# A change to a kernel

A Trainium2 kernel in raw Bass. Each change is traced through the code before it is run; then its result is given, and at the end why.

## The inputs

The reference program's inputs, by name, type and shape:

~~~text
x: float32 [6250, 128]
src: int32 [206250]
dst: int32 [206250]
L0_gnn_W1: float32 [128, 128]
L0_gnn_b1: float32 [128]
L0_gnn_W2: float32 [256, 128]
L0_gnn_b2: float32 [128]
L0_gnn_W3: float32 [128, 128]
L0_gnn_b3: float32 [128]
L1_gnn_we_dst: float32 [128]
L1_gnn_we_src: float32 [128]
L1_gnn_be: float32 []
L1_gnn_w_proj: float32 [128, 128]
L1_gnn_b_proj: float32 [128]
L1_gnn_w1: float32 [256, 128]
L1_gnn_b1: float32 [128]
L1_gnn_w2: float32 [128, 128]
L1_gnn_b2: float32 [128]
L1_gnn_gamma: float32 [128]
L1_gnn_beta: float32 [128]
~~~

## The kernel

This version passes the check below. Parts that the changes do not touch are left out, as marked.

~~~python
import concourse.bass as bass
from concourse import mybir
from contextlib import ExitStack
N = 6250
E = 206250
F = 128
T = 128
TILES = -(-E // T)
PASS = 52
PASSES = TILES // PASS
GT = 4
GROUPS = PASS // GT
SC = PASS // 2
HC = SC // 2
HALVES = 2 * PASSES
QG = -(-SC // GT)
AHEAD = 4
# ... lines 18 to 22 left out
COLS = TILES // ROWS
CH = 512
CHUNKS = N // CH
SB = CH // 128
STEPS = CHUNKS + 1
# ... lines 28 to 34 stand in the diff
SLOPE = 0.01
# ... lines 36 to 41 stand in the diff
          w1, bb1, w2, bb2, gamma, beta, out):
    fp32, bf16, i32 = mybir.dt.float32, mybir.dt.bfloat16, mybir.dt.int32
    ALU, ACT = mybir.AluOpType, mybir.ActivationFunctionType
    ds = bass.ds
    nc.disable_value_cache = True
    p_tab = nc.dram_tensor("p_tab", (NP, F), fp32, kind="Internal").ap()
    q_tab = nc.dram_tensor("q_tab", (NP, F), fp32, kind="Internal").ap()
    x1_tab = nc.dram_tensor("x1_tab", (NP, TAB), fp32, kind="Internal").ap()
    meta = nc.dram_tensor("meta", (5, TILES * T), bf16, kind="Internal").ap()
    ld_d = nc.dram_tensor("ld_d", (1, NP), fp32, kind="Internal").ap()
# ... lines 52 to 55 left out
    with ctx:
        def sb(name, shape, dt=fp32):
            return ctx.enter_context(nc.sbuf_tensor(name, shape, dt))
        def sem(name):
            return ctx.enter_context(nc.semaphore(name))
        iota_2 = sb("iota_2", [128, 128, 2])
        iota_w = iota_2[:, :, 0]
        ident, iota_n, ones = sb("ident", [128, 128]), sb("iota_n", [128, 128]), sb("ones", [128, 128])
        W1s, W2s, Wpq, W3s = sb("W1s", [128, 128]), sb("W2s", [128, 2, 128]), sb("Wpq", [128, 2, 128]), sb("W3s", [128, 128])
        wprojs, w1s, w2s = sb("wprojs", [128, 128]), sb("w1s", [128, 2, 128]), sb("w2s", [128, 128])
# ... lines 66 to 73 stand in the diff
        base = rows[64:65, :].bitcast(i32)
        blk = rows[32:33, :]
        res = rows[96:97, :]
        X = sb("X", [128, BLOCKS, TAB])
        accT = sb("accT", [128, NP])
        G = sb("G", [128, PASS, TAB])
        ZW = 21760
        Z = sb("Z", [128, ZW])
# ... lines 82 to 88 stand in the diff
            for s in shape:
                n *= s
            words = n if dt != bf16 else n // 2
            assert top[0] + words <= ZW
            part = Z[:, top[0]:top[0] + words]
            top[0] += words
            assert top[0] <= ZW, top[0]
            if dt != fp32:
                part = part.bitcast(dt)
            if len(shape) == 2:
                part = part.rearrange("p (a b) -> p a b", a=shape[0])
            if len(shape) == 3:
                part = part.rearrange("p (a b c) -> p a b c", a=shape[0], b=shape[1])
            return part
# ... lines 103 to 113 left out
        OH = [z([CH]) for _ in range(3)]
        M1 = [z([CH]) for _ in range(3)]
        S = [z([CH]) for _ in range(3)]
        STs = [z([CH]) for _ in range(3)]
        EOH = [z([GT, 128]) for _ in range(3)]
        top[0] = 0
        cacc = z([NP])
        H = cacc
        z2 = top[0]
        near = z([2, SC * T], bf16)
# ... lines 124 to 131 stand in the diff
        ldB = z([128])
        lw_b = EW[AHEAD - 1].rearrange("p a b -> p (a b)")[:, 0:LW]
        mts = [z([3, T], bf16) for _ in range(2)]
        fw, bk, mM, low, lg = (z([T]) for _ in range(5))
        dif, exd = z([T + 1]), z([T + 1])
        top[0] = z4
        LW3 = z([TILES, 3], bf16)
# ... lines 139 to 151 stand in the diff
        carry = sb("carry", [128, 1])
        evr = sb("evr", [128, 2, 2, SC])
        bank = [ctx.enter_context(nc.psum_tensor(f"bank{i}", [128, 512], fp32)) for i in range(8)]
        weights_in, first_in, src_in, dst_in, base_in = (sem(n) for n in ("weights_in", "first_in", "src_in", "dst_in", "base_in"))
        x_in = [sem(f"x_in{i}") for i in range(len(X_TURNS))]
        consts, pads, prep, ident_ok, wsub_ok = sem("consts"), sem("pads"), sem("prep"), sem("ident_ok"), sem("wsub_ok")
        wproj_ok = sem("wproj_ok")
        w1_tr, w1_cp, fold_mm, fold_ok = sem("w1_tr"), sem("w1_cp"), sem("fold_mm"), sem("fold_ok")
        xt_tr, xt_cp, pq_mm, pq_ev = (sem(n) for n in ("xt_tr", "xt_cp", "pq_mm", "pq_ev"))
        pq_out = [sem(f"pq_out{i}") for i in range(4)]
        meta_out, cont_out, list_tr, list_ev = sem("meta_out"), sem("cont_out"), sem("list_tr"), sem("list_ev")
        landed = [sem(f"landed{g}") for g in range(GROUPS)]
        win_in = [sem(f"win_in{g}") for g in range(GROUPS)]
# ... lines 165 to 173 stand in the diff
        rows_landed = [sem(f"rows_landed{i}") for i in range(4)]
        x1_back = sem("x1_back")
        ld_put, lw_ok, near_in = [sem(f"ld_put{i}") for i in range(2)], sem("lw_ok"), [sem(f"near_in{i}") for i in range(2)]
        sq2_a, oh2_ok, z_ld, z_mm, low_ok, lg_ok, sc_ok, last_tr, run_ok, run_tr, cr, dif_ok, exp_ok, ev_tr, ev_ok = (sem(n) for n in (
            "sq2_a", "oh2_ok", "z_ld", "z_mm", "low_ok", "lg_ok", "sc_ok", "last_tr", "run_ok", "run_tr", "cr", "dif_ok", "exp_ok", "ev_tr", "ev_ok"))
# ... lines 179 to 188 stand in the diff
                eng.wait_ge(s, n)
        def settle(eng, name):
            eng.sem_inc(turns[name], 1)
        def over(eng, full, stages, width=None, tail=None):
            lag = max(k for k, _ in stages)
            first = 4
            def step(h, p, static):
                for k, f in stages:
                    if static and not 0 <= h - k <= full:
                        continue
                    f(h - k, (p - k) % 2, tail if static and h - k == full else width)
            for h in range(first):
                step(h, h % 2, True)
            assert lag <= first and full % 2 == 0
            with eng.Fori(first // 2, full // 2) as i:
                step(i * 2, 0, False)
                step(i * 2 + 1, 1, False)
            for h in range(full, full + 1 + lag):
                step(h, h % 2, True)
        def in_turn(n, stages):
            for step in range(n + max(k for k, _ in stages)):
                for k, f in stages:
                    if 0 <= step - k < n:
                        f(step - k)
        def groups(stages):
            in_turn(K0, [(k, lambda n, f=f: f(n, n % GROUPS)) for k, f in stages])
# ... lines 215 to 219 left out
        def bases(engine, t, n):
            _, got = nc.values_load_multi_w_load_instructions(base[0:1, ds(t, n)], engines=(engine,), min_val=0, max_val=NP - 128,
                                                             skip_runtime_bounds_check_because="a destination is a node, so below N")
            return got
        def load_x(eng, turn):
            for h in X_TURNS[turn]:
                if h < CHUNKS:
                    eng.dma_start(X[:, h * SB:(h + 1) * SB, 0:F], x[h * CH:(h + 1) * CH, :].rearrange("(p b) f -> p b f", b=SB)).then_inc(x_in[turn], 16)
                else:
                    eng.dma_start(X[0:LP, SB * CHUNKS:BLOCKS, 0:F], x[CHUNKS * CH:N - LR, :].rearrange("(p b) f -> p b f", b=SB)).then_inc(x_in[turn], 16)
                    eng.dma_start(X[LP:LP + 1, SB * CHUNKS:SB * CHUNKS + LR, 0:F], x[N - LR:N, :].rearrange("(p b) f -> p b f", b=LR)).then_inc(x_in[turn], 16)
        def x_ready(eng, h):
            for turn, steps in enumerate(X_TURNS):
                if h in steps:
                    eng.wait_ge(x_in[turn], 16 * (len(steps) + (CHUNKS in steps)))
        def lists_out(eng, ks):
# ... lines 236 to 244 stand in the diff
            return a.rearrange("f (b q) -> f q b", b=SB)
        def places(s):
            return LWd[:, s, :].rearrange("p (j m) -> p j m", m=SP3 + 3)[:, :, 0:3]
        def tiles_of(c):
            return c * LW, min(TILES, (c + 1) * LW)
# ... lines 250 to 253 left out
        def _(sp):
# ... lines 255 to 277 left out
            def spread(i, half):
                a, b = ((0, 7), (7, GROUPS))[half]
                after(sp, scan_ok, (i - 1) * GROUPS + b)
                for k in range(2):
                    sp.dma_start(bc[:, k, a * CH:b * CH],
                                 meta[k:k + 1, ds(i * (PASS * T) + a * CH, (b - a) * CH)].broadcast_to([128, (b - a) * CH])).then_inc(bc_in[half], 16)
            for k in range(K0):
                i, g = divmod(k, GROUPS)
# ... lines 286 to 288 left out
                if k == GROUPS:
                    with nc.allow_non_contiguous_dma(reason="one number for each tile"):
# ... lines 291 to 308 stand in the diff
                sp.dma_start(near[:, s, :], meta[4:5, ds(q * (SC * T), SC * T)].broadcast_to([128, SC * T])).then_inc(near_in[s], 16)
                after(sp, dif_ok, q - 1)
                sp.dma_start(mts[s][0:SC], meta[1:4, ds(q * (SC * T), SC * T)].rearrange("k (t e) -> t k e", e=T)).then_inc(meta_in[s], 16)
# ... lines 312 to 314 left out
            for h in range(STEPS):
                sp.dma_start(X[:, h * SB:(h + 1) * SB, 0:F], x1_tab[h * CH:(h + 1) * CH, 0:F].rearrange("(p b) f -> p b f", b=SB)).then_inc(x1_back, 16)
            sp.wait_ge(sum_ok, TILES)
            sp.dma_start(den_d[:, :], cacc[127:128, 0:N]).then_inc(den_out, 16)
            sp.wait_ge(den_out, 16)
            sp.dma_start(dens[0:RP, :], den_d[0, :].rearrange("(p c) -> p c", p=RP)).then_inc(den_in, 16)
            sp.wait_ge(inv_ok, 1)
# ... lines 322 to 338 stand in the diff
            end = (COLS - 1) * whole
            nc.gpsimd.memset(ident[:, :], 0.0).then_inc(turns["pool"], 1)
            pool.wait_ge(turns["pool"], 1)
            nc.gpsimd.affine_select(out=ident[:, :], in_=ident[:, :], compare_op=ALU.not_equal, fill=1.0, base=0,
# ... lines 343 to 345 left out
            pool.dma_start(S0[0:ROWS - 1, COLS - 1, :], src[end:(TILES - 1) * T].rearrange("(p e) -> p e", e=T)).then_inc(src_in, 16)
# ... lines 347 to 371 left out
            for p in range(4):
                pool.wait_ge(pq_out[p], 32 * len(range(p, STEPS, 4)))
            def gather(to, of, t):
                return pool.indirect_dma_start(to, None, of, bass.IndirectOffsetOnAxis(ap=srcT[:, t:t + 1], axis=0))
            for k in range(PASSES * GROUPS):
                g = k % GROUPS
                after(pool, x_mm, k - GROUPS + 1)
                for j in range(GT):
                    gather(G[:, g * GT + j, 0:F], q_tab[:, :], k * GT + j).then_inc(landed[g], 16)
# ... lines 381 to 398 stand in the diff
                    gather(ring(q * SC + j), x1_tab[:, :], q * SC + j).then_inc(rows_landed[q % 4], 16)
        @block.scalar
        def _(act):
            for to, of in ((W1s[:, :], W1[:, :]), (W2s[:, :, :], W2.rearrange("(a k) n -> k a n", a=2)),
                           (brow[:, 0, :], b2.rearrange("(a n) -> a n", a=1).broadcast_to([128, 128]))):
                act.dma_start(to, of).then_inc(first_in, 16)
            with nc.allow_non_contiguous_dma(reason="a vector"):
                act.dma_start(B1, b1.rearrange("(n a) -> n a", a=1)).then_inc(first_in, 16)
# ... lines 407 to 422 left out
            in_turn(STEPS, [(0, x_evacs)])
            act.dma_start(W3s[:, :], W3[:, :]).then_inc(weights_in, 16)
            for to, of in ((wprojs[0:127, :], w_proj[1:128, :]),
                           (wprojs[127:128, :], b_proj.rearrange("(a n) -> a n", a=1)), (wproj0[:, :], w_proj[0:1, :].broadcast_to([128, 128])),
                           (w1s[:, :, :], w1.rearrange("(a k) n -> k a n", a=2)), (w2s[:, :], w2[:, :]),
                           (wsrc_row[:, :], we_src.rearrange("(a n) -> a n", a=1).broadcast_to([128, 128]))):
# ... lines 429 to 435 stand in the diff
            keep_list(endT, 2)
            act.wait_ge(prep, 6)
# ... lines 438 to 444 stand in the diff
                    act.wait_ge(bc_in[g // 7], k // GROUPS * 32 + 32)
                nc.scalar.activation(SQ[k % 3], bc[:, 0, g * CH:(g + 1) * CH], ACT.Square, bias=neg_p).then_inc(dist_ok, 1)
            def one_hot(k, g):
                act.wait_ge(dist_ok, k + 1)
                nc.scalar.activation(OH[k % 3], SQ[k % 3], ACT.Relu, bias=ones[:, 0:1], scale=-1.0).then_inc(oh_ok, 1)
            def relu(k, g):
# ... lines 451 to 453 left out
                nc.scalar.activation(M1[k % 3], bank[k % 2][:, :], ACT.Relu).then_inc(relu_ok, 1)
            def evac(k, g):
                if k + 3 >= K0:
                    act.wait_ge(o_mm, k - 2)
                act.wait_ge(s_tr, k + 1)
# ... lines 459 to 485 stand in the diff
                    act.wait_ge(near_in[s], (q - s) * 8 + 16)
                after(act, oh2_ok, i)
                nc.scalar.activation(SQ2, near[:, s, c * HC * T:(c + 1) * HC * T], ACT.Square, bias=neg_p).then_inc(sq2_a, 1)
            def near_hot(q, s, c):
                act.wait_ge(sq2_a, 2 * q + c + 1)
                after(act, z_ld, 2 * (q - 1) + c + 1)
                nc.scalar.activation(OH2[c], SQ2, ACT.Relu, bias=ones[:, 0:1], scale=-1.0).then_inc(oh2_ok, 1)
# ... lines 493 to 551 left out
            def relu1(c, p, w):
                act.wait_ge(h1_mm, c + 1)
                after(act, h2_mm, c - 1)
                nc.scalar.activation(h1[p][:, 0:w], bank[2 + p][:, 0:w], ACT.Relu, bias=BB1).then_inc(h1_ok, 1)
            def relu2(c, p, w):
                act.wait_ge(h2_mm, c + 1)
                settle(act, "act")
                nc.scalar.activation(H[:, ds(c * CH, w)], bank[4 + p][:, 0:w], ACT.Relu, bias=BB2).then_inc(h2_ok, 1)
            over(act, CHUNKS, [(0, spread_inv), (1, expo), (2, relu1), (3, relu2)], width=CH, tail=N - CHUNKS * CH)
# ... lines 561 to 573 stand in the diff
            pe.wait_ge(first_in, 64)
            nc.tensor.transpose(bank[6][:, 0:128], W1s[:, :], ident[:, :]).then_inc(w1_tr, 1)
# ... lines 576 to 578 left out
            nc.tensor.matmul(bank[6][:, 256:512], B1.broadcast_to([128, 128]), wpq, start=True, stop=True)
            nc.tensor.matmul(bank[7][:, 0:256], W1T, wpq, start=True, stop=True).then_inc(fold_mm, 1)
            def tr_x(h):
                x_ready(pe, h)
                after(pe, xt_cp, h - 1)
                for b in range(SB):
                    last = nc.tensor.transpose(bank[h % 2][:, b * 128:(b + 1) * 128], X[:, h * SB + b, 0:F], ident[:, :])
                last.then_inc(xt_tr, 1)
            def mm_pq(h):
# ... lines 588 to 591 left out
                for b in range(SB):
                    last = nc.tensor.matmul(bank[2 + h % 2 * 2 + b // 2][:, b % 2 * 256:(b % 2 + 1) * 256], xTs[h % 2][:, b * 128:(b + 1) * 128],
                                            Wf, start=True, stop=True)
                last.then_inc(pq_mm, 1)
            def tr_list(of, n, need):
                pe.wait_ge(prep, need)
                for c in range(COLS):
# ... lines 599 to 601 left out
                    nc.tensor.transpose(bank[6 + u % 2][:, c % 4 * ROWS:(c % 4 + 1) * ROWS], of[0:ROWS, c, :],
                                        ident[0:ROWS, 0:ROWS]).then_inc(list_tr, 1)
# ... lines 604 to 606 left out
                    tr_list(srcF, 0, 1)
            in_turn(STEPS, [(0, tr_x), (1, mm_pqs)])
# ... lines 609 to 615 stand in the diff
                pe.wait_ge(landed[g], i * 64 + 64)
                pe.wait_ge(win_in[g], i * 64 + 64)
                pe.wait_ge(oh_ok, k + 1)
                for j in range(GT):
                    o = bank[k % 2][:, j * 128:(j + 1) * 128]
                    nc.tensor.matmul(o, G[:, g * GT + j, 0:F], ident[:, :], start=True, stop=False, is_transpose=True)
                    last = nc.tensor.matmul(o, Pwin[:, g * GT + j, :], OH[k % 3][:, j * 128:(j + 1) * 128], start=False, stop=True)
                last.then_inc(x_mm, 1)
# ... lines 624 to 627 left out
            def tr_s(k, g):
# ... lines 629 to 631 left out
                for j in range(GT):
                    last = nc.tensor.transpose(bank[4 + k % 2][:, j * 128:(j + 1) * 128], S[k % 3][:, j * 128:(j + 1) * 128], ident[:, :])
                last.then_inc(s_tr, 1)
            def pick(k, g):
# ... lines 636 to 638 left out
                for j in range(GT):
                    last = nc.tensor.matmul(bank[6 + k % 2][:, j * 128:(j + 1) * 128], STs[k % 3][:, j * 128:(j + 1) * 128],
# ... lines 641 to 665 stand in the diff
                if c == 0:
                    pe.wait_ge(base_rows, 2)
                    pe.wait_ge(ldB_in, 16)
                    pe.wait_ge(x1t_ok, STEPS)
                after(pe, lw3_ok, c - 1)
                nc.tensor.matmul(blks[0:BLOCKS, 0:b - a], ones[32:33, 0:BLOCKS], blk[:, a:b], start=True, stop=True)
                nc.tensor.matmul(ress[:, 0:b - a], ones[96:97, :], res[:, a:b], start=True, stop=True).then_inc(blk_mm, 1)
            def pick_windows(c):
                a, b = tiles_of(c)
                _, _, low_w, high_w = chunk_banks(c)
# ... lines 676 to 678 left out
            def dst_logit(q, s, j):
# ... lines 680 to 683 left out
                done = nc.tensor.matmul(bank[4 + s][0:SP3, 0:T], LWd[:, s, j * SP3:(j + 1) * SP3], OH2[j // HC][:, j % HC * T:(j % HC + 1) * T],
# ... lines 685 to 707 left out
            def sums(n):
# ... lines 709 to 711 left out
                for j, t in enumerate(tiles_in(n)):
                    last = nc.tensor.matmul(bank[n % 4][:, j * 128:(j + 1) * 128], ring(t)[:, 1:F + 1], EW[n % (AHEAD + 1)][:, j, :], start=True, stop=True)
# ... lines 714 to 755 left out
            def mm_h1(c, p, w):
# ... lines 757 to 759 left out
                nc.tensor.matmul(bank[2 + p][:, 0:w], w1s[:, 1, :], accT[:, ds(c * CH, w)], start=False, stop=True).then_inc(h1_mm, 1)
            def mm_h2(c, p, w):
                pe.wait_ge(h1_ok, c + 1)
                after(pe, h2_ok, c - 1)
                nc.tensor.matmul(bank[4 + p][:, 0:w], w2s[:, :], h1[p][:, 0:w], start=True, stop=True).then_inc(h2_mm, 1)
            pe.wait_ge(sum_ok, TILES)
# ... lines 766 to 778 stand in the diff
            done = [0]
            def chain(ins):
                done[0] += 1
                ins.then_inc(turns["dve"], 1)
                dve.wait_ge(turns["dve"], done[0])
            R = slice(0, ROWS)
# ... lines 785 to 794 left out
            bias = brow[:, :, :].rearrange("p a n -> p (a n)")
# ... lines 796 to 835 left out
            def scan(k, g):
# ... lines 837 to 840 left out
            def ends(*tiles):
                def f(k, g):
                    for j in tiles:
                        made = v.tensor_scalar(EOH[k % 3][:, j, :], iota_w, endT[:, k * GT + j:k * GT + j + 1], None, ALU.is_equal)
                    if j == GT - 1:
                        made.then_inc(eoh_ok, 1)
                return f
            def add_up(j):
                def f(k, g):
                    if j == 0:
                        at[0] = bases(mybir.EngineType.DVE, k * GT, GT)
                        dve.wait_ge(o_mm, k + 1)
                    win = accT[:, ds(at[0][j], 128)]
# ... lines 854 to 910 stand in the diff
                dve.wait_ge(low_ok, q + 1)
# ... lines 912 to 916 left out
                v.tensor_tensor_scan(out=fw[0:SC, :], data0=starts, data1=lg[0:SC, :], initial=NEG, op0=ALU.add, op1=ALU.max).then_inc(sc_ok, 1)
                v.tensor_tensor_scan(out=bk[0:SC, ::-1], data0=finishes[:, ::-1], data1=lg[0:SC, ::-1], initial=NEG, op0=ALU.add, op1=ALU.max).then_inc(sc_ok, 1)
# ... lines 919 to 947 left out
            def split_windows(c):
                a, b = tiles_of(c)
                _, ress, low_w, high_w = (x[:, 0:b - a] for x in chunk_banks(c))
# ... lines 951 to 961 left out
            def weigh(n, j):
# ... lines 963 to 966 left out
                made = v.tensor_scalar(EW[n % (AHEAD + 1)][:, j, :], iota_w, relT[:, t:t + 1], evr[:, q % 2, 0, t % SC:t % SC + 1], ALU.is_equal, ALU.mult)
                if t + 1 == tiles_in(n).stop:
                    made.then_inc(ew_ok, 1)
            def sum_up(n, j, at):
# ... lines 971 to 973 left out
                win = cacc[:, ds(at, 128)]
                after(dve, sum_ok, t)
                v.scalar_tensor_tensor(out=win, in0=win, scalar=evr[:, n // QG % 2, 1, t % SC:t % SC + 1], in1=bank[n % 4][:, j * 128:(j + 1) * 128],
                                       op0=ALU.mult, op1=ALU.add).then_inc(sum_ok, 1)
# ... lines 978 to 984 stand in the diff
                for step in steps:
# ... lines 986 to 990 left out
            for n in range(HALVES * QG):
# ... lines 992 to 994 left out
                made = n + AHEAD
# ... lines 996 to 1016 left out
            def signs(c, p, w):
# ... lines 1018 to 1020 left out
                v.tensor_scalar(mn[p][:, 0:w], Y[p][:, 0:w], 0.0, None, ALU.min).then_inc(mm_ok, 1)
            def elu(c, p, w):
# ... lines 1023 to 1025 left out
                v.scalar_tensor_tensor(out=ctxb[p][:, 0:w], in0=ex[p][:, 0:w], scalar=-1.0, in1=mx[p][:, 0:w], op0=ALU.add, op1=ALU.add).then_inc(ctx_ok, 1)
            def col_stats(c, p, w):
# ... lines 1028 to 1034 stand in the diff
            over(dve, CHUNKS, [(0, ratio), (0, signs), (1, elu), (4, col_stats)], width=CH, tail=N - CHUNKS * CH)
            dve.wait_ge(bn_ok, CHUNKS + 1)
            v.bn_aggr(bnmv[:, :], bnst[:, :, :].rearrange("p a b -> p (a b)")).then_inc(aff_ok, 2)
            dve.wait_ge(aff_ok, 3)
            v.reciprocal(scl[:, :], scl[:, :]).then_inc(aff_ok, 1)
            dve.wait_ge(aff_ok, 4)
            v.tensor_tensor(scl[:, :], scl[:, :], GAM, ALU.mult).then_inc(aff_ok, 1)
            dve.wait_ge(aff_ok, 5)
# ... lines 1043 to 1057 stand in the diff
def kernel(**inputs):
    import numpy as _np
# ... lines 1060 to 1072 left out
~~~

## The check

Each version is built for the chip and then run in the instruction-level simulator with its race detector on. The run must end, and the outputs must be finite and agree with the reference within bounds. A version can fail by a data race, a semaphore race, a deadlock, NaN or inf, wrong values, a read of memory that it has not written, or a refusal by the build. The simulator fills memory that was never written with NaN and refuses most reads of bytes that still belong to an earlier tile. The race detector takes semaphore waits and drains, with what follows from them, as order. Queue order serves between TensorE's matmuls and transposes, except in the row-tile case below; on another engine it does not order a compute instruction's write after an earlier compute instruction's read, whatever the distance. It also counts as data races, when nothing orders them, two engines on one PSUM bank and 32-partition quadrant, reads included; two matmuls from different row tiles of one tiling mode into one bank and quadrant; and two Pool instructions in which different Q7 cores both read or both write the same 16 partitions, the cores being counted from each operand's start partition. A wait on an engine's compute instruction covers its earlier compute instructions. Most reads of SBUF or PSUM bytes last written under another tensor's name are refused, padding included.

## Change 1, to the kernel above

~~~diff
--- before.py
+++ after.py
@@ -28,7 +28,6 @@
 BLOCKS = SB * STEPS
 NP = BLOCKS * 128
 LP, LR = divmod(N - CHUNKS * CH, SB)
-EVEN, ODD = (STEPS + 1) // 2, STEPS // 2
 RP = 125
 TAB = 132
 EPS = 1e-5
@@ -36,6 +35,8 @@
 NEG = -1.0e38
 X_TURNS = ((0, 1), (2, 4), (6, 8, 10), (3, 5, 7), (9, 11, 12))
 K0 = PASSES * GROUPS
+BATCHES = ((0, 2), (3, 5), (6, 8), (9, 10), (11, 12))
+NBANKS, NSTG, NLAG = 6, 6, 4
 assert TILES == PASS * PASSES == ROWS * COLS and PASS == GT * GROUPS
 assert CHUNKS % 2 == 0 and LP > 0 and LR > 0 and N % RP == 0
 def build(nc, x, src, dst, W1, b1, W2, b2, W3, b3, we_dst, we_src, be, w_proj, b_proj,
@@ -66,8 +67,8 @@
         brow = sb("brow", [128, 2, 128])
         wsrc_row = sb("wsrc_row", [128, 128])
         wproj0 = sb("wproj0", [128, 128])
-        cols = sb("cols", [128, 10])
-        B1, B3, BB1, BB2, GAM, BET, WDST, BE, neg_p, pos_p = (cols[:, i:i + 1] for i in range(10))
+        cols = sb("cols", [128, 11])
+        B1, B3, BB1, BB2, GAM, BET, WDST, BE, neg_p, pos_p, WSRC = (cols[:, i:i + 1] for i in range(11))
         srcT, relT, endT = sb("srcT", [128, TILES], i32), sb("relT", [128, TILES]), sb("endT", [128, TILES])
         rows = sb("rows", [128, TILES])
         cont = rows[0:1, :]
@@ -82,7 +83,8 @@
         stats = sb("stats", [128, BLOCKS, 6])
         mean, var, rstd, nmr, tmp = (sb(n, [128, BLOCKS]) for n in ("mean", "var", "rstd", "nmr", "tmp"))
         bnst, bnmv = sb("bnst", [128, CHUNKS + 1, 6]), sb("bnmv", [128, 2])
-        scl, shf, eps = sb("scl", [128, 1]), sb("shf", [128, 1]), sb("eps", [128, 1])
+        scl, shf, eps, wsum = (sb(n, [128, 1]) for n in ("scl", "shf", "eps", "wsum"))
+        xw, lsd = sb("xw", [128, BLOCKS]), sb("lsd", [128, BLOCKS])
         top = [0]
         def z(shape, dt=fp32):
             n = 1
@@ -124,8 +126,8 @@
         SQ2 = z([HC * T], bf16)
         OH2 = [z([HC * T], bf16) for _ in range(2)]
         z4 = top[0]
-        nrm = [z([SB, 128]) for _ in range(2)]
-        lrows = [z([SB * 2, 128]) for _ in range(2)]
+        more_stg = [z([CH]) for _ in range(NSTG - 2)]
+        lrows = [z([CH]) for _ in range(2)]
         LWd = z([2, SC * (SP3 + 3)], bf16)
         z3 = [z([T]) for _ in range(2)]
         EW = [z([GT, 128]) for _ in range(AHEAD)]
@@ -139,13 +141,12 @@
         EW.append(z([GT, 128]))
         top[0] = z2
         rec, Y, mn, mx, ex, ctxb, h1 = ([z([CH]) for _ in range(2)] for _ in range(7))
-        outs = [z([SB, 128]) for _ in range(2)]
+        outs = [z([SB, 128]) for _ in range(2)] + [r.rearrange("p (a b) -> p a b", a=SB) for r in rec]
         inv = z([N])[0:1, :]
         contS = sb("contS", [128, COLS])
         dens = sb("dens", [128, N // RP])
-        stg = [sb(f"stg{i}", [128, CH]) for i in range(2)]
-        lrow = [lrows[p].rearrange("p a b -> p (a b)")[0:1, 0:CH] for p in range(2)]
-        lprod = [lrows[p][:, SB:2 * SB, :] for p in range(2)]
+        stg = [sb(f"stg{i}", [128, CH])[:, :] for i in range(2)] + more_stg
+        lrow = [lrows[p][0:1, :] for p in range(2)]
         run = sb("run", [128, 2, SC + 1])
         sel = sb("sel", [128, SC])
         hot0, hot1, lw_f = (endT[:, i * LW:(i + 1) * LW] for i in range(3))
@@ -165,9 +166,9 @@
         bc_in = [sem(f"bc_in{i}") for i in range(2)]
         dist_ok, oh_ok, x_mm, relu_ok, v_mm, scan_ok, s_tr, st_ok, eoh_ok, o_mm, acc_ok = (sem(n) for n in (
             "dist_ok", "oh_ok", "x_mm", "relu_ok", "v_mm", "scan_ok", "s_tr", "st_ok", "eoh_ok", "o_mm", "acc_ok"))
-        n1_st, n1_tr, n1_add, n1_bn, stat_ok, sq_ok = (sem(n) for n in ("n1_st", "n1_tr", "n1_add", "n1_bn", "stat_ok", "sq_ok"))
-        sc1_ok, nm_ok, lp_ok, ls_ok, cp_ok, n1_t2, x1t_ok, ld_mm, ldb_ok, tab_out = (sem(n) for n in (
-            "sc1_ok", "nm_ok", "lp_ok", "ls_ok", "cp_ok", "n1_t2", "x1t_ok", "ld_mm", "ldb_ok", "tab_out"))
+        n1_st, n1_tr, n1_dots, n1_bn, n1_var, n1_sq, n1_sc, n1_nm, xw_ok = (sem(n) for n in (
+            "n1_st", "n1_tr", "n1_dots", "n1_bn", "n1_var", "n1_sq", "n1_sc", "n1_nm", "xw_ok"))
+        ls_ok, n1_t2, x1t_ok, ld_mm, ldb_ok, tab_out = (sem(n) for n in ("ls_ok", "n1_t2", "x1t_ok", "ld_mm", "ldb_ok", "tab_out"))
         cleared = sem("cleared")
         z3_ok, ldB_in, base_rows, blk_mm, hot_ok, win_mm, lw3_ok = (sem(n) for n in ("z3_ok", "ldB_in", "base_rows", "blk_mm", "hot_ok", "win_mm", "lw3_ok"))
         meta_in = [sem(f"meta_in{i}") for i in range(2)]
@@ -179,10 +180,10 @@
         ew_ok, t_mm, sum_ok = sem("ew_ok"), sem("t_mm"), sem("sum_ok")
         y_ok, c_mm, mm_ok, ex_ok, ctx_ok, h1_mm, h1_ok, h2_mm, h2_ok, bn_ok = (sem(n) for n in (
             "y_ok", "c_mm", "mm_ok", "ex_ok", "ctx_ok", "h1_mm", "h1_ok", "h2_mm", "h2_ok", "bn_ok"))
-        aff_ok, n2_st, n2_tr, n2_add, n2_bn, stat2_ok, sq2_ok, sc2_ok, nm2_ok = (sem(n) for n in (
-            "aff_ok", "n2_st", "n2_tr", "n2_add", "n2_bn", "stat2_ok", "sq2_ok", "sc2_ok", "nm2_ok"))
+        aff_ok, n2_st, n2_tr, n2_bn, n2_var, n2_sq, n2_sc, n2_nm = (sem(n) for n in (
+            "aff_ok", "n2_st", "n2_tr", "n2_bn", "n2_var", "n2_sq", "n2_sc", "n2_nm"))
         den_out, den_in, inv_ok, rec_ok = (sem(n) for n in ("den_out", "den_in", "inv_ok", "rec_ok"))
-        out_done = [sem(f"out_done{i}") for i in range(2)]
+        out_done = [sem(f"out_done{i}") for i in range(4)]
         turns = {e: sem(f"turns_{e}") for e in ("pool", "act", "dve", "dve_waits", "pe", "sp")}
         def after(eng, s, n):
             if not isinstance(n, int) or n > 0:
@@ -236,9 +237,11 @@
             for k in ks:
                 eng.dma_start(meta[k, :].rearrange("(c p e) -> p c e", p=ROWS, e=T), metaS[0:ROWS, k]).then_inc(meta_out, 16)
         def step_of(h):
-            return X[:, ds(h * SB, SB), 0:F]
-        def block_of(h, b):
-            return X[:, ds(h * SB + b, 1), 0:F].rearrange("p a b -> p (a b)")
+            return X[:, h * SB:(h + 1) * SB, 0:F]
+        def blocks(a):
+            return a.rearrange("p (b f) -> p b f", b=SB)
+        def one_of(a, b):
+            return a.rearrange("f (q b) -> f b q", b=SB)[:, b, :]
         def in_order(a):
             return a.rearrange("f (q b) -> f q b", b=SB)
         def by_block(a):
@@ -291,18 +294,17 @@
                         sp.dma_start(cont_d[0, :].rearrange("(c p) -> p c", p=ROWS), contS[0:ROWS, :]).then_inc(cont_out, 16)
                     sp.wait_ge(cont_out, 16)
                     sp.dma_start(cont, cont_d[:, :]).then_inc(cont_out, 16)
-            def store_tab(h, p, w):
-                sp.wait_ge(cp_ok, h + 1)
+            def store_tab(h):
+                sp.wait_ge(n1_nm, h + 1)
                 sp.wait_ge(ls_ok, h + 1)
-                settle(sp, "sp")
-                sp.dma_start(x1_tab[ds(h * CH, CH), :].rearrange("(p b) f -> p b f", b=SB), X[:, ds(h * SB, SB), :]).then_inc(tab_out, 16)
-            def store_ld(h, p, w):
+                sp.dma_start(x1_tab[h * CH:(h + 1) * CH, :].rearrange("(p b) f -> p b f", b=SB), X[:, h * SB:(h + 1) * SB, :]).then_inc(tab_out, 16)
+            def store_ld(h):
                 sp.wait_ge(ldb_ok, h + 1)
-                settle(sp, "sp")
-                sp.dma_start(ld_d[:, ds(h * CH, CH)], lrow[p]).then_inc(ld_put[p], 16)
-            over(sp, CHUNKS, [(0, store_tab), (1, store_ld)])
-            sp.wait_ge(ld_put[0], 16 * EVEN)
-            sp.wait_ge(ld_put[1], 16 * ODD)
+                sp.dma_start(ld_d[:, h * CH:(h + 1) * CH], lrow[h % 2]).then_inc(ld_put[h % 2], 16)
+            in_turn(STEPS, [(0, store_tab)])
+            in_turn(STEPS, [(0, store_ld)])
+            for p in range(2):
+                sp.wait_ge(ld_put[p], 16 * len(range(p, STEPS, 2)))
             sp.dma_start(ldB[0:BLOCKS, :], ld_d[0, :].rearrange("(b p) -> b p", p=128)).then_inc(ldB_in, 16)
             def load_group(q, s):
                 after(sp, sq2_a, 2 * (q - 1))
@@ -322,17 +324,17 @@
             sp.dma_start(inv_d[0, :].rearrange("(p c) -> p c", p=RP), dens[0:RP, :]).then_inc(den_out, 16)
             sp.wait_ge(den_out, 32)
             sp.dma_start(inv, inv_d[:, :]).then_inc(den_in, 16)
-            def store_out(h, p, w):
-                sp.wait_ge(nm2_ok, h + 1)
-                settle(sp, "sp")
-                if w:
-                    sp.dma_start(out[CHUNKS * CH:N - LR, :].rearrange("(p b) f -> p b f", b=SB), outs[p][0:LP]).then_inc(out_done[p], 16)
-                    sp.dma_start(out[N - LR:N, :].rearrange("(p b) f -> p b f", b=LR), outs[p][LP:LP + 1, 0:LR, :]).then_inc(out_done[p], 16)
+            def store_out(h):
+                sp.wait_ge(n2_nm, h + 1)
+                o = h % 4
+                if h == CHUNKS:
+                    sp.dma_start(out[CHUNKS * CH:N - LR, :].rearrange("(p b) f -> p b f", b=SB), outs[o][0:LP]).then_inc(out_done[o], 16)
+                    sp.dma_start(out[N - LR:N, :].rearrange("(p b) f -> p b f", b=LR), outs[o][LP:LP + 1, 0:LR, :]).then_inc(out_done[o], 16)
                 else:
-                    sp.dma_start(out[ds(h * CH, CH), :].rearrange("(p b) f -> p b f", b=SB), outs[p]).then_inc(out_done[p], 16)
-            over(sp, CHUNKS, [(0, store_out)], tail=1)
-            sp.wait_ge(out_done[0], 16 * (EVEN + 1))
-            sp.wait_ge(out_done[1], 16 * ODD)
+                    sp.dma_start(out[h * CH:(h + 1) * CH, :].rearrange("(p b) f -> p b f", b=SB), outs[o]).then_inc(out_done[o], 16)
+            in_turn(STEPS, [(0, store_out)])
+            for o in range(4):
+                sp.wait_ge(out_done[o], 16 * (len(range(o, STEPS, 4)) + (o == CHUNKS % 4)))
         @block.gpsimd
         def _(pool):
             whole = ROWS * T
@@ -381,18 +383,12 @@
             pool.wait_ge(acc_ok, TILES)
             nc.gpsimd.memset(cacc, 0.0).then_inc(cleared, 1)
             nc.gpsimd.memset(LWd, 0.0).then_inc(cleared, 1)
-            def src_product(h, p, w):
-                pool.wait_ge(nm_ok, h + 1)
-                settle(pool, "pool")
-                after(pool, ls_ok, h - 1)
-                settle(pool, "pool")
-                nc.gpsimd.tensor_tensor(lprod[p], nrm[p], wsrc_row[:, :].unsqueeze(1).broadcast_to([128, SB, F]), ALU.mult).then_inc(lp_ok, 1)
-            pool.wait_ge(weights_in, 16 * 14)
-            over(pool, CHUNKS, [(0, src_product)])
             for g in range(GROUPS):
                 pool.wait_ge(landed[g], 64 * PASSES)
             pool.wait_ge(tab_out, 16 * STEPS)
             for q in range(PASSES * 2):
+                if q == 2:
+                    pool.wait_ge(n1_t2, STEPS)
                 for j in range(SC):
                     if j % GT == 0:
                         after(pool, t_mm, (q - 4) * QG + j // GT + 1)
@@ -429,7 +425,7 @@
                 act.dma_start(to, of).then_inc(weights_in, 16)
             with nc.allow_non_contiguous_dma(reason="a few vectors"):
                 for to, of in ((B3, b3), (BB1, bb1), (BB2, bb2), (GAM, gamma),
-                               (BET, beta), (WDST, we_dst)):
+                               (BET, beta), (WDST, we_dst), (WSRC, we_src)):
                     act.dma_start(to, of.rearrange("(n a) -> n a", a=1)).then_inc(weights_in, 16)
                 act.dma_start(BE, be.rearrange("(n a) -> n a", a=1).broadcast_to([128, 1])).then_inc(weights_in, 16)
             keep_list(relT, 1)
@@ -438,7 +434,7 @@
             lists_out(act, (2, 3))
             act.wait_ge(prep, 7)
             lists_out(act, (4,))
-            act.wait_ge(weights_in, 16 * 14)
+            act.wait_ge(weights_in, 16 * 15)
             act.wait_ge(consts, 10)
             def distance(k, g):
                 if g in (0, 7):
@@ -459,27 +455,33 @@
                 nc.scalar.copy(STs[k % 3], bank[4 + k % 2][:, :]).then_inc(st_ok, 1)
             groups([(0, distance), (0, one_hot), (1, relu), (4, evac)])
             act.wait_ge(acc_ok, TILES)
-            def bias_relu(h, p, w):
-                after(act, n1_tr, h - 1)
-                settle(act, "act")
-                nc.scalar.activation(by_block(stg[p][:, :]), in_order(accT[:, ds(h * CH, CH)]), ACT.Relu, bias=B3).then_inc(n1_st, 1)
-            over(act, CHUNKS, [(0, bias_relu)])
-            act.wait_ge(stat_ok, 1)
-            nc.scalar.activation(tmp[:, :], var[:, :], ACT.Sqrt, bias=eps[:, :]).then_inc(sq_ok, 1)
-            def keep(h, p, w):
-                act.wait_ge(nm_ok, h + 1)
-                settle(act, "act")
-                nc.scalar.copy(step_of(h), nrm[p]).then_inc(cp_ok, 1)
-            def keep_t(h, p, w):
+            def bias_relu(h):
+                after(act, n1_tr, h - NSTG + 1)
+                nc.scalar.activation(stg[h % NSTG], accT[:, h * CH:(h + 1) * CH], ACT.Relu, bias=B3).then_inc(n1_st, 1)
+            def norm_step(h, to, measured, rooted, scaled, done):
+                i, (a, z) = [(i, b) for i, b in enumerate(BATCHES) if b[0] <= h <= b[1]][0]
+                if h == a:
+                    c = slice(a * SB, (z + 1) * SB)
+                    act.wait_ge(measured, i + 1)
+                    nc.scalar.activation(tmp[:, c], var[:, c], ACT.Sqrt, bias=eps[:, :]).then_inc(rooted, 1)
+                    act.wait_ge(scaled, i + 1)
+                for b in range(SB):
+                    c = h * SB + b
+                    last = nc.scalar.activation(to[:, b, :], bank[h % NBANKS][:, b * 128:(b + 1) * 128], ACT.Identity, bias=nmr[:, c:c + 1], scale=rstd[:, c:c + 1])
+                last.then_inc(done, 1)
+            def norm_1(h):
+                norm_step(h, step_of(h), n1_var, n1_sq, n1_sc, n1_nm)
+            nc.scalar.activation(scl[:, :], eps[:, :], ACT.Sqrt)
+            in_turn(STEPS, [(0, bias_relu), (NLAG, norm_1)])
+            def keep_t(h):
                 act.wait_ge(n1_t2, h + 1)
-                settle(act, "act")
-                nc.scalar.copy(in_order(accT[:, ds(h * CH, CH)]), by_block(bank[2 + p][:, :])).then_inc(x1t_ok, 1)
-            def keep_ld(h, p, w):
+                nc.scalar.copy(in_order(accT[:, h * CH:(h + 1) * CH]), by_block(bank[6 + h % 2][:, :])).then_inc(x1t_ok, 1)
+            def keep_ld(h):
+                p = h % 2
                 act.wait_ge(ld_mm, h + 1)
                 after(act, ld_put[p], (h - p) * 8)
-                settle(act, "act")
                 nc.scalar.activation(lrow[p], bank[4 + p][0:1, :], ACT.Identity, bias=BE[0:1, :]).then_inc(ldb_ok, 1)
-            over(act, CHUNKS, [(0, keep), (0, keep_t), (1, keep_ld)])
+            in_turn(STEPS, [(0, keep_t), (1, keep_ld)])
             def near_square(q, s, c):
                 i = 2 * q + c
                 if c == 0:
@@ -561,13 +563,13 @@
             act.wait_ge(aff_ok, 2)
             nc.scalar.activation(scl[:, :], bnmv[:, 1:2], ACT.Sqrt, bias=eps[:, :]).then_inc(aff_ok, 1)
             act.wait_ge(aff_ok, 7)
-            def affine(h, p, w):
-                after(act, n2_tr, h - 1)
-                settle(act, "act")
-                nc.scalar.activation(by_block(stg[p][:, :]), in_order(H[:, ds(h * CH, CH)]), ACT.Identity, bias=shf[:, :], scale=scl[:, :]).then_inc(n2_st, 1)
-            over(act, CHUNKS, [(0, affine)])
-            act.wait_ge(stat2_ok, 1)
-            nc.scalar.activation(tmp[:, :], var[:, :], ACT.Sqrt, bias=eps[:, :]).then_inc(sq2_ok, 1)
+            def affine(h):
+                after(act, n2_tr, h - NSTG + 1)
+                nc.scalar.activation(stg[h % NSTG], H[:, h * CH:(h + 1) * CH], ACT.Identity, bias=shf[:, :], scale=scl[:, :]).then_inc(n2_st, 1)
+            def norm_2(h):
+                after(act, out_done[h % 4], 16 * (h // 4))
+                norm_step(h, outs[h % 4], n2_var, n2_sq, n2_sc, n2_nm)
+            in_turn(STEPS, [(0, affine), (NLAG, norm_2)])
         @block.tensor
         def _(pe):
             pe.wait_ge(ident_ok, 1)
@@ -609,7 +611,7 @@
             tr_list(rel, 1, 2)
             tr_list(relend, 2, 5)
             pe.wait_ge(pq_ev, 2 * STEPS)
-            pe.wait_ge(weights_in, 16 * 14)
+            pe.wait_ge(weights_in, 16 * 15)
             pe.wait_ge(consts, 10)
             def pre(k, g):
                 i = k // GROUPS
@@ -641,25 +643,34 @@
                                             EOH[k % 3][:, j, :], start=True, stop=True)
                 last.then_inc(o_mm, 1)
             groups([(0, pre), (1, mm3), (3, tr_s), (5, pick)])
-            def tr_1(h, p, w):
-                pe.wait_ge(n1_st, h + 1)
-                after(pe, n1_add, h - 1)
+            def sum_step(h, made, done, normed):
+                o = bank[h % NBANKS]
+                after(pe, normed, h - NBANKS + 1)
+                nc.tensor.matmul(blocks(o[:, :]), ident[:, :], step_of(h), start=True, stop=False)
+                pe.wait_ge(made, h + 1)
                 for b in range(SB):
-                    last = nc.tensor.transpose(bank[p][:, b * 128:(b + 1) * 128], stg[p][:, b * 128:(b + 1) * 128], ident[:, :])
+                    last = nc.tensor.matmul(o[:, b * 128:(b + 1) * 128], one_of(stg[h % NSTG], b), ident[:, :], start=False, stop=(b == SB - 1))
+                return last
+            def sum_1(h):
+                last = sum_step(h, n1_st, n1_tr, n1_nm)
+                after(pe, n1_dots, h - 1)
+                for b in range(SB):
+                    last = nc.tensor.matmul(bank[6 + h % 2][:, b:b + 1], one_of(stg[h % NSTG], b), WSRC, start=True, stop=True)
                 last.then_inc(n1_tr, 1)
-            over(pe, CHUNKS, [(0, tr_1)])
-            def tr_2(h, p, w):
-                pe.wait_ge(nm_ok, h + 1)
+            pe.wait_ge(acc_ok, TILES)
+            in_turn(STEPS, [(0, sum_1)])
+            def tr_2(h):
                 after(pe, x1t_ok, h - 1)
                 for b in range(SB):
-                    last = nc.tensor.transpose(bank[2 + p][:, b * 128:(b + 1) * 128], nrm[p][:, b, :], ident[:, :])
+                    last = nc.tensor.transpose(bank[6 + h % 2][:, b * 128:(b + 1) * 128], X[:, h * SB + b, 0:F], ident[:, :])
                 last.then_inc(n1_t2, 1)
-            def mm_ld(h, p, w):
+            def mm_ld(h):
                 pe.wait_ge(x1t_ok, h + 1)
                 after(pe, ldb_ok, h - 1)
-                settle(pe, "pe")
-                nc.tensor.matmul(bank[4 + p][0:1, :], WDST, accT[:, ds(h * CH, CH)], start=True, stop=True).then_inc(ld_mm, 1)
-            over(pe, CHUNKS, [(0, tr_2), (1, mm_ld)])
+                nc.tensor.matmul(bank[4 + h % 2][0:1, :], WDST, accT[:, h * CH:(h + 1) * CH], start=True, stop=True).then_inc(ld_mm, 1)
+            pe.wait_ge(n1_nm, STEPS)
+            pe.wait_ge(n1_dots, STEPS)
+            in_turn(STEPS, [(0, tr_2), (1, mm_ld)])
             def spread_base(c):
                 a, b = tiles_of(c)
                 blks, ress, _, _ = chunk_banks(c)
@@ -766,13 +777,11 @@
             pe.wait_ge(wproj_ok, 1)
             pe.wait_ge(den_in, 32)
             over(pe, CHUNKS, [(0, mm_c), (2, mm_h1), (3, mm_h2)], width=CH, tail=N - CHUNKS * CH)
-            def tr_3(h, p, w):
-                pe.wait_ge(n2_st, h + 1)
-                after(pe, n2_add, h - 1)
-                for b in range(SB):
-                    last = nc.tensor.transpose(bank[p][:, b * 128:(b + 1) * 128], stg[p][:, b * 128:(b + 1) * 128], ident[:, :])
-                last.then_inc(n2_tr, 1)
-            over(pe, CHUNKS, [(0, tr_3)])
+            def sum_2(h):
+                sum_step(h, n2_st, n2_tr, n2_nm).then_inc(n2_tr, 1)
+            pe.wait_ge(h2_ok, STEPS)
+            pe.wait_ge(x1_back, 16 * STEPS)
+            in_turn(STEPS, [(0, sum_2)])
         @block.vector
         def _(dve):
             v = nc.vector
@@ -854,57 +863,58 @@
                     after(dve, acc_ok, k * GT + j)
                     v.tensor_tensor(win, win, bank[6 + k % 2][:, j * 128:(j + 1) * 128], ALU.add).then_inc(acc_ok, 1)
                 return f
-            groups([(6, add_up(0)), (2, scan), (6, add_up(1)), (4, ends(0)), (6, add_up(2)), (4, ends(1)), (6, add_up(3)), (4, ends(2, 3))])
-            def add_to_x(sem_tr, sem_add):
-                def f(h, p, w):
-                    dve.wait_ge(sem_tr, h + 1)
-                    xs = step_of(h)
-                    v.tensor_tensor(xs, xs, bank[p][:, :].rearrange("p (b f) -> p b f", b=SB), ALU.add).then_inc(sem_add, 1)
-                return f
-            def row_stats(sem_add, sem_bn):
-                def f(h, p, w):
-                    dve.wait_ge(sem_add, h + 1)
-                    settle(dve, "dve_waits")
-                    for b in range(SB):
-                        v.bn_stats(stats[:, ds(h * SB + b, 1), :].rearrange("p a b -> p (a b)"), block_of(h, b)).then_inc(sem_bn, 1)
-                return f
-            def moments(sem_bn, ready):
-                dve.wait_ge(sem_bn, BLOCKS)
-                me, ve, mo, vo = (stats[:, :, k] for k in (1, 2, 4, 5))
-                chain(v.tensor_tensor(tmp[:, :], me, mo, ALU.subtract))
-                chain(v.tensor_tensor(mean[:, :], me, mo, ALU.add))
-                chain(v.tensor_tensor(var[:, :], ve, vo, ALU.add))
-                chain(v.tensor_tensor(tmp[:, :], tmp[:, :], tmp[:, :], ALU.mult))
-                chain(v.tensor_scalar(mean[:, :], mean[:, :], 0.5, None, ALU.mult))
-                chain(v.tensor_scalar(tmp[:, :], tmp[:, :], 0.25, None, ALU.mult))
-                v.scalar_tensor_tensor(out=var[:, :], in0=var[:, :], scalar=1.0 / F, in1=tmp[:, :], op0=ALU.mult, op1=ALU.add).then_inc(ready, 1)
-            def scales(sq):
-                dve.wait_ge(sq, 1)
-                chain(v.reciprocal(rstd[:, :], tmp[:, :]))
-                chain(v.scalar_tensor_tensor(out=nmr[:, :], in0=mean[:, :], scalar=-1.0, in1=rstd[:, :], op0=ALU.mult, op1=ALU.mult))
-            over(dve, CHUNKS, [(0, add_to_x(n1_tr, n1_add)), (1, row_stats(n1_add, n1_bn))])
-            moments(n1_bn, stat_ok)
-            scales(sq_ok)
-            def scale_step(done, scaled):
-                def f(h, p, w):
-                    after(dve, done, h - 1)
-                    v.tensor_tensor(stg[p][:, :].rearrange("p (b f) -> p b f", b=SB), step_of(h),
-                                    rstd[:, ds(h * SB, SB)].unsqueeze(2).broadcast_to([128, SB, F]), ALU.mult).then_inc(scaled, 1)
-                return f
-            def shifted(p, h, to):
-                return v.tensor_tensor(to, stg[p][:, :].rearrange("p (b f) -> p b f", b=SB),
-                                       nmr[:, ds(h * SB, SB)].unsqueeze(2).broadcast_to([128, SB, F]), ALU.add)
-            def shift_step(h, p, w):
-                dve.wait_ge(sc1_ok, h + 1)
-                after(dve, cp_ok, h - 1)
-                after(dve, n1_t2, h - 1)
-                after(dve, lp_ok, h - 1)
-                shifted(p, h, nrm[p]).then_inc(nm_ok, 1)
-            def src_logit(h, p, w):
-                dve.wait_ge(lp_ok, h + 1)
-                v.tensor_reduce(out=X[:, ds(h * SB, SB), F + 1:F + 2].rearrange("p a b -> p (a b)"), in_=lprod[p],
-                                axis=mybir.AxisListType.X, op=ALU.add).then_inc(ls_ok, 1)
-            over(dve, CHUNKS, [(0, scale_step(nm_ok, sc1_ok)), (1, shift_step), (3, src_logit)])
+            def x_product(k, g):
+                h, odd = divmod(k - 20, 2)
+                if 0 <= h < STEPS and not odd:
+                    if h == 0:
+                        dve.wait_ge(weights_in, 16 * 15)
+                        v.tensor_reduce(out=wsum[:, :], in_=wsrc_row[:, :], axis=mybir.AxisListType.X, op=ALU.add)
+                    v.tensor_tensor(blocks(stg[h % 2]), step_of(h), wsrc_row[:, :].unsqueeze(1).broadcast_to([128, SB, F]), ALU.mult).then_inc(xw_ok, 1)
+                if 0 <= h < STEPS and odd:
+                    dve.wait_ge(xw_ok, 2 * h + 1)
+                    v.tensor_reduce(out=xw[:, h * SB:(h + 1) * SB], in_=blocks(stg[h % 2]), axis=mybir.AxisListType.X, op=ALU.add).then_inc(xw_ok, 1)
+            groups([(0, x_product), (6, add_up(0)), (2, scan), (6, add_up(1)), (4, ends(0)), (6, add_up(2)), (4, ends(1)), (6, add_up(3)), (4, ends(2, 3))])
+            def row_stats(h, done):
+                for b in range(SB):
+                    made = v.bn_stats(stats[:, h * SB + b, :], bank[h % NBANKS][:, b * 128:(b + 1) * 128])
+                made.then_inc(done, 1)
+            def moments(i, counted, measured):
+                a, z = BATCHES[i]
+                c = slice(a * SB, (z + 1) * SB)
+                dve.wait_ge(counted, z + 1)
+                me, ve, mo, vo = (stats[:, c, k] for k in (1, 2, 4, 5))
+                v.tensor_tensor(mean[:, c], me, mo, ALU.add)
+                v.tensor_tensor(var[:, c], ve, vo, ALU.add)
+                chain(v.tensor_tensor(tmp[:, c], me, mo, ALU.subtract))
+                chain(v.scalar_tensor_tensor(out=tmp[:, c], in0=tmp[:, c], scalar=0.25, in1=tmp[:, c], op0=ALU.mult, op1=ALU.mult))
+                v.scalar_tensor_tensor(out=var[:, c], in0=var[:, c], scalar=1.0 / F, in1=tmp[:, c], op0=ALU.mult, op1=ALU.add).then_inc(measured, 1)
+            def scales(i, rooted, ready):
+                a, z = BATCHES[i]
+                c = slice(a * SB, (z + 1) * SB)
+                dve.wait_ge(rooted, i + 1)
+                chain(v.reciprocal(rstd[:, c], tmp[:, c]))
+                v.scalar_tensor_tensor(out=nmr[:, c], in0=mean[:, c], scalar=-0.5, in1=rstd[:, c], op0=ALU.mult, op1=ALU.mult).then_inc(ready, 1)
+                return c
+            def in_batches(stats_step, measure, scale):
+                for i, (a, z) in enumerate(BATCHES):
+                    for h in range(a, z + 1):
+                        stats_step(h)
+                        if h == a and i > 0:
+                            scale(i - 1)
+                    measure(i)
+                scale(len(BATCHES) - 1)
+            def stats_1(h):
+                dve.wait_ge(n1_tr, h + 1)
+                c = slice(h * SB, (h + 1) * SB)
+                v.tensor_tensor(lsd[:, c], bank[6 + h % 2][:, 0:SB], xw[:, c], ALU.add).then_inc(n1_dots, 1)
+                row_stats(h, n1_bn)
+            def src_logits(i):
+                c = scales(i, n1_sq, n1_sc)
+                chain(v.tensor_tensor(lsd[:, c], lsd[:, c], rstd[:, c], ALU.mult))
+                v.scalar_tensor_tensor(out=X[:, c, F + 1], in0=nmr[:, c], scalar=wsum[:, :], in1=lsd[:, c],
+                                       op0=ALU.mult, op1=ALU.add).then_inc(ls_ok, BATCHES[i][1] + 1 - BATCHES[i][0])
+            dve.wait_ge(xw_ok, 2 * STEPS)
+            in_batches(stats_1, lambda i: moments(i, n1_bn, n1_var), src_logits)
             def scans(q):
                 s = q % 2
                 starts, finishes = (mts[s][0:SC, k, :] for k in range(2))
@@ -978,7 +988,6 @@
             dve.wait_ge(ls_ok, STEPS)
             dve.wait_ge(cont_out, 32)
             dve.wait_ge(cleared, 3)
-            dve.wait_ge(cp_ok, STEPS)
             in_turn(LCH, [(0, hot_blocks), (0, split_windows)])
             steps = (scans, running_max, exponents)
             for q in range(2):
@@ -1028,7 +1037,7 @@
                 dve.wait_ge(h2_ok, c + 1)
                 settle(dve, "dve_waits")
                 v.bn_stats(bnst[:, ds(c, 1), :].rearrange("p a b -> p (a b)"), H[:, ds(c * CH, w)]).then_inc(bn_ok, 1)
-            dve.wait_ge(weights_in, 16 * 14)
+            dve.wait_ge(weights_in, 16 * 15)
             v.tensor_tensor(wprojs[0:127, :], wprojs[0:127, :], wproj0[0:127, :], ALU.subtract).then_inc(wproj_ok, 1)
             dve.wait_ge(den_in, 16)
             v.reciprocal(dens[0:RP, :], dens[0:RP, :]).then_inc(inv_ok, 1)
@@ -1043,15 +1052,10 @@
             v.scalar_tensor_tensor(out=shf[:, :], in0=bnmv[:, 0:1], scalar=-1.0, in1=scl[:, :], op0=ALU.mult, op1=ALU.mult).then_inc(aff_ok, 1)
             dve.wait_ge(aff_ok, 6)
             v.tensor_tensor(shf[:, :], shf[:, :], BET, ALU.add).then_inc(aff_ok, 1)
-            dve.wait_ge(x1_back, 16 * STEPS)
-            over(dve, CHUNKS, [(0, add_to_x(n2_tr, n2_add)), (1, row_stats(n2_add, n2_bn))])
-            moments(n2_bn, stat2_ok)
-            scales(sq2_ok)
-            def finish(h, p, w):
-                dve.wait_ge(sc2_ok, h + 1)
-                after(dve, out_done[p], (h - p) * 8)
-                shifted(p, h, outs[p]).then_inc(nm2_ok, 1)
-            over(dve, CHUNKS, [(0, scale_step(nm2_ok, sc2_ok)), (1, finish)])
+            def stats_2(h):
+                dve.wait_ge(n2_tr, h + 1)
+                row_stats(h, n2_bn)
+            in_batches(stats_2, lambda i: moments(i, n2_bn, n2_var), lambda i: scales(i, n2_sq, n2_sc))
 _INS = ['x', 'src', 'dst', 'L0_gnn_W1', 'L0_gnn_b1', 'L0_gnn_W2', 'L0_gnn_b2', 'L0_gnn_W3', 'L0_gnn_b3',
         'L1_gnn_we_dst', 'L1_gnn_we_src', 'L1_gnn_be', 'L1_gnn_w_proj', 'L1_gnn_b_proj', 'L1_gnn_w1', 'L1_gnn_b1',
         'L1_gnn_w2', 'L1_gnn_b2', 'L1_gnn_gamma', 'L1_gnn_beta']
~~~

### Trace

1. The diff, in order.
- Constants: `EVEN, ODD` go; `BATCHES`, `NBANKS, NSTG, NLAG = 6, 6, 4` arrive.
- `cols` gains `WSRC`. New `wsum`, `xw`, `lsd`.
- Z layout: `nrm` becomes `more_stg` (4 x [CH]) and `lrows` shrinks to [CH]. `outs` gains two views of `rec`, and `stg` grows to 6.
- Semaphores renamed; `out_done` goes to 4.
- SP: static store loops.
- Pool: `src_product` removed, and a wait on `n1_t2` added at `q == 2`.
- ACT: `bias_relu`/`norm_1` and `affine`/`norm_2`, four steps apart; `keep` removed.
- PE: `sum_step` adds X and stg in banks 0 to 5, with dot products in banks 6 and 7; `tr_2` reads X.
- DVE: `x_product` inside the groups, batched moments, `src_logits`; the `cp_ok` wait removed.

2. `weights_in`. W3s is 1, the tuple of six transfers makes 7, seven vectors with WSRC make 14, and BE makes 15. The waits for `16 * 15` match.

3. `x_product`. At k=20, h=0 writes stg[0] and `xw_ok` becomes 1; at k=21 the wait is for 1, then the reduce makes 2. Can h=2 overwrite stg[0] before reduce 0 has read it? At k=23 the queue waited for `xw_ok` 3, which covers increment 2. The last step is h=12 at k=44 and 45, ending at 26, and `dve.wait_ge(xw_ok, 2 * STEPS)` covers `wsum` too. X has landed because DVE's earlier `o_mm` waits follow PE's `x_ready` waits. ACT's first stg write waits for `acc_ok` at TILES, which follows these reads.

4. PE sums. For h=0, the `start=True` matmul covers all 512 columns of bank 0, then four `start=False` matmuls add stg columns q*4+b, matching the `(p b)` node order. At h=6, `after(pe, normed, 1)` means norm 0 has read bank 0, and norm 0 itself followed its batch's statistics. Dots at h=2 wait for `n1_dots` 1, so bank 6 is free. X's pad rows now take part in a product with ident. The pad writes are in left-out lines, and nothing printed shows them non-finite.

5. Is there a cycle? ACT step 4 runs bias_relu(4), then norm_1(0), which needs `n1_sc` 1. DVE issues scale(0) after stats 3, and that needs only `n1_tr` 4. Norm 3 at ACT step 7 needs scale(1), after stats 6; PE sum 6 needs `n1_nm` 1 and `n1_st` 7, both present. Norm 6 at step 10 needs stats 9, so sum 9 needs `n1_nm` 4: norm 3 is done. Norm 9 at step 13 needs stats 11, hence `n1_nm` 6, which is met. Norm 11 at step 15 needs sum 12 and `n1_nm` 7, also met. No cycle.

6. Batched arithmetic. `chain` on the tmp subtraction covers mean and var, which were issued before it. The variance is (ve+vo)/128 + 0.25*(me-mo)^2, and nmr uses -0.5 times the sum of means. `src_logits` reads nmr after a chain on the later lsd multiply. The `ls_ok` increments are 3+3+3+2+2 = 13. The logit is rstd*(dot + xw) + nmr*wsum, as needed.

7. Removed waits. LW3 lies over more_stg and lrow[0]; DVE reaches its write through `win_mm`, behind PE's waits for `ldB_in` and `x1t_ok`. Gathers from q=2 wait for `n1_t2`, so X's transpose reads are over. These close.

8. Z layout in words. `cacc` takes 0 to 6656, so z2 = 6656. `near` is 2*26*128/2 = 3328, to 9984. SQ2 is 13*128/2 = 832, to 10816. Two OH2 add 1664, so z4 = 12480. Hence stg[2] = 12480 to 12992, stg[3] = 12992 to 13504, stg[4] = 13504 to 14016, stg[5] = 14016 to 14528. The new lrows run from 14528 to 15552, so the sum of the replaced parts stays 3072.

9. The last phase restarts with `top[0] = z2`. The seven pairs take 7*2*512 = 7168 words, 6656 to 13824. Then outs[0] = 13824 to 14336, outs[1] = 14336 to 14848, and inv = 14848 to 21098. Did the old code have stg here? No: both stg were separate SBUF tensors and `nrm` was phase 1 only. Now `affine` uses all six stg in this phase. stg[4] shares 13824 to 14016 with outs[0]; stg[5] shares 14016 to 14336 with outs[0] and 14336 to 14528 with outs[1].

10. Are the two uses kept apart in time? `in_turn(STEPS, [(0, affine), (NLAG, norm_2)])` at step 4 runs affine(4), writing stg[4], then norm_2(0), writing `outs[0]`. `after(act, out_done[0], 0)` waits for nothing. `norm_step` waits for `n2_var` 1 and `n2_sc` 1. scale(0) follows stats_2(3), which needs `n2_tr` 4, that is PE sums 0 to 3. PE sum 4 reads stg[4] after `n2_st` 5, and nothing makes norm_2(0) wait for `n2_tr` 5. So ACT's write of words 13824 to 14016 is unordered with PE's read of those words. The two ACT writes there are linked by waits: `n2_sc` 1 follows `n2_sq` 1, which ACT's Sqrt raises after affine(4), and a wait on an engine's compute instruction covers its earlier compute instructions.

11. Further trips. affine(5) at step 5 writes stg[5] over outs[0] and outs[1], while SP's store_out(0) DMA reads `outs[0]` after `n2_nm` 1. affine(5) uses `after(act, n2_tr, 0)`, no wait, and no `out_done` wait either. Affine(10) and affine(11) meet outs[0] and outs[1] again through stg[4] and stg[5]. The values would be damaged as well, since stg[4]'s tail can be replaced before PE reads it. The two `rec` views at 6656 to 7680 touch no stg.

12. Weighing: phase 1 traces clean, its banks and batches ordered. In the second normalisation the overlap of stg[4] and stg[5] with outs[0] and outs[1] follows from printed sizes, and no wait separates the accesses. Wrong output values would come from the same overlap, but the unordered accesses are met first. The forecast is a data race in SBUF, first between norm_2(0) and the stg[4] accesses.

Verdict before the run: it fails with a data race (chance of passing: 4 in 100).

### Result

The version failed with a data race.

~~~text
RaceCondition: Single-core race (core 0)
WRITE(Z) without proper synchronization with prior op READ(Z) which is PE instruction #10878, but this WRITE is only synchronized with PE instructions through #10876.
Prior Instruction I-43535 :  PE Matmult wait:S[n2_st]>=5 out=[dt.float32@bank4_set:[[512, 128], [1, 128]]] in=[dt.float32@ident_set:[[128, 128], [1, 128]], dt.float32@Z_set+13504:[[21760, 128], [4, 128]]] start_tensor_calc=False stop_tensor_calc=False tile_size=(128, 128) tile_position=(0, 0) 
Current Instruction I-27926 : ACT Activation wait:S[n2_sc]>=1 out=[dt.float32@Z_set+13824:[[21760, 128], [1, 128]]] in=[dt.float32@bank0_set:[[512, 128], [1, 128]], dt.float32@nmr_set:[[52, 128], [1, 1]], dt.float32@rstd_set:[[52, 128], [1, 1]], 0] func=ActivationFunctionType.Identity 
~~~

## Trying a fix

Steps 9 and 10 found this: PE reads `stg[4]` at Z+13504, stride 4, after `n2_st` 5, while norm_2(0) on ACT writes `outs[0]` at Z+13824 on `n2_sc` 1 alone. A repair must give `outs` words outside all six `stg` tiles; `rec` and `Y`, words 6656 to 8704, are idle by then.

~~~diff
--- before.py
+++ after.py
@@ -142,5 +142,6 @@
         top[0] = z2
         rec, Y, mn, mx, ex, ctxb, h1 = ([z([CH]) for _ in range(2)] for _ in range(7))
-        outs = [z([SB, 128]) for _ in range(2)] + [r.rearrange("p (a b) -> p a b", a=SB) for r in rec]
+        outs = [r.rearrange("p (a b) -> p a b", a=SB) for r in rec + Y]
+        top[0] += 2 * CH
         inv = z([N])[0:1, :]
         contS = sb("contS", [128, COLS])
~~~

All four output tiles now lie in words 6656 to 8704, below `stg[2]` at 12480 and above `H`, which ends at 6656. The skipped 1024 words keep `inv` at 14848 to 21098, so the space total holds. The last use of `Y` likely precedes `aff_ok` 7, through the context and MLP stages. `out_done` still guards each reuse. The remaining risk is a fault later in the second normalisation that the race hid. Chance of passing: 88 in 100.

The patched version passed the check.

The run confirms that the reported race is gone and no other shows; the patched version was not run on a chip. The patch cures the fault and gives up 1024 skipped words. "`n2_sc` 1 alone" is not exact: `norm_step` also waits for `measured`, which does not cover PE's sum 4 either. "A repair must give `outs` words outside all six `stg` tiles" is too strict: moving `stg` instead, or a wait between each overlapping pair of uses, could also repair it (neither was run). That `rec` and `Y` are idle rests partly on left-out lines. `mn` and `mx` are another place for two of the tiles.

## Why change 1 failed

The deciding rule is the check's: an access by one engine and a later write by another to the same bytes need a wait between them. Before the change the two `stg` buffers were tensors outside Z, so `outs` shared no bytes with them.

A chip could give wrong values: engines order only through semaphores, per the Trainium skill's architecture page. Norm_2(0) can replace words that PE has yet to read. Affine(5), with no `out_done` wait, can also write over `outs[0]` while store_out(0) is still reading it (not run).

The trace in hindsight. Steps 8 to 10 decided it: the word sums hold, and step 10 named the pair that the message reports. Step 11's further overlaps are the same layout fault, and the patched version has none of them.

Step 4 left open whether X's pad rows are finite, and step 7 rested on a `win_mm` wait in left-out lines. The patched version, which changes only where `outs` lies and skips the words it held, passed the check with both unchanged.

To carry over. When buffers carved from a shared scratch area gain a use in a later phase, add up word ranges for every later allocation made after the pointer restarts, and look for an order made by waits between each overlapping pair of uses of which at least one is a write.
